# A change to a kernel

A Trainium2 kernel in Tile for eight cores. Each change is traced through the code before it is run; then its result is given, and at the end why.

## The inputs

From the reference program:

~~~python
kernel_name = 'mk_adj_resnorm_d2_adj_r2_be95af'
~~~

The reference program's inputs, by name, type and shape, before any split over the cores:

~~~text
x: bfloat16 [64, 128, 384]
adj: bfloat16 [64, 128, 128]
L0_gnn_W_left: bfloat16 [2, 384, 384]
L0_gnn_W_right: bfloat16 [2, 384, 384]
L0_gnn_W_lin: bfloat16 [2, 384, 384]
L0_gnn_b_lin: bfloat16 [2, 384]
L0_gnn_ln_a: bfloat16 [2, 384]
L0_gnn_ln_b: bfloat16 [2, 384]
L1_gnn_Wq: bfloat16 [384, 384]
L1_gnn_Wk: bfloat16 [384, 384]
L1_gnn_Wv: bfloat16 [384, 384]
L1_gnn_bv: bfloat16 [384]
L1_gnn_Wo: bfloat16 [384, 384]
L1_gnn_bo: bfloat16 [384]
~~~

## The kernel

This version passes the check below. Parts that the changes do not touch are left out, as marked.

~~~python
import math
from contextlib import ExitStack
from concourse import mybir
import concourse.tile as tile
from concourse.libnrt import PhysicalAddress, get_dma_mask_from_physical, logical_to_physical_core_id
BF = mybir.dt.bfloat16
F32 = mybir.dt.float32
AF = mybir.ActivationFunctionType
OP = mybir.AluOpType
CORES = ("core_a", "core_b", "hbm")
H = 384
NB = 8
SIZES = (1,) * 8
NS = len(SIZES)
SAFE = (1e-24, 1e24)
SAFE_ADJ = 20.0
FIRST = [sum(SIZES[:s]) for s in range(NS)]
WHERE = [(s, b) for s in range(NS) for b in range(SIZES[s])]
TEMPER_INV = float(1.0 / (384.0 ** 0.5))
SCALE = float(384.0 ** -0.5)
BESSEL = float((384.0 / 383.0) ** 0.5)
ROOT = float(384.0 ** -0.5)
LOGK = -22.0
KS = float(math.exp(LOGK))
LAT = {"ALL": 0.0, "PE": 197.0, "ACT": 155.0, "DVE": 135.0, "POOL": 85.0, "SP": 1300.0, "DMA": 0.0}
STAGGER = 2000.0
TURN_Z = (4, 5, 6, 7)
TURN_X = (0, 1, 2, 3, 4)
BANKS = {"b": 8}
BIAS = {"DVE": 100.0, "POOL": -200.0}
def input_shard_spec():
    return {"x": (CORES, None, None), "adj": (CORES, None, None)}
class Task:
    __slots__ = ("eng", "fn", "deps", "acq", "rel", "s", "succ", "cp", "ndep", "ready", "idx")
    def __init__(self, eng, fn, deps, acq, rel, s, ready, idx):
        self.eng, self.fn, self.acq, self.rel, self.s, self.ready, self.idx = eng, fn, acq, rel, s, ready, idx
        self.deps = [d for d in deps if d is not None]
        self.succ, self.cp, self.ndep = [], 0.0, len(self.deps)
        for d in self.deps:
            d.succ.append(self)
class Plan:
    def __init__(self):
        self.tasks = []
        self.busy = {}
    def add(self, eng, fn, deps=(), acq=None, rel=None, s=0, ready=0.0):
        t = Task(eng if isinstance(eng, dict) else dict([eng]), fn, deps, acq, rel, s, ready, len(self.tasks))
        self.tasks.append(t)
        return t
    def run(self):
        for t in reversed(self.tasks):
# ... lines 51 to 54 left out
        left = len(self.tasks)
# ... lines 56 to 91 left out
        return max(v for k, v in free.items() if k != "SP")
def mm(n, k=1):
    return k * (0.515 * n + 3.0)
def act(n, ptr=0, sb=False):
    return 0.833 * n + (92.0 if sb else 50.0) + 93.0 * ptr
def dve(n, x=1.0):
    return 1.04 * n / x + 65.0
def kernel(tc: tile.TileContext, ins: dict, outs: list) -> None:
    nc = tc.nc
    out = outs[0]
    V, S, G, PE = nc.vector, nc.scalar, nc.gpsimd, nc.tensor
    plan = Plan()
    add = plan.add
    with ExitStack() as es:
        cst = es.enter_context(tc.sbuf_pool(name="cst", bufs=1))
        big = es.enter_context(tc.sbuf_pool(name="big", bufs=1))
        wk = es.enter_context(tc.sbuf_pool(name="wk", bufs=4))
        sm = es.enter_context(tc.sbuf_pool(name="sm", bufs=8))
        ps = es.enter_context(tc.psum_pool(name="ps", bufs=8))
        def bank(shape, dt=F32):
            return ps.tile(shape, dt, name="bk", tag="b", bufs=8)
        x_sb = cst.tile([128, NB, H], BF, name="x_sb")
        adj_sb = cst.tile([128, NB, 128], BF, name="adj_sb")
        w = {}
        at = {}
        xin = ins["x"].rearrange("b p f -> p b f")
        ain = ins["adj"].rearrange("b p f -> p b f")
        queue = {"sp": 80.0, "act": 80.0, "pool": 2600.0, "gen": 0.0, "dma": 0.0, "done": []}
        def arrive(key, busy, eng=None, turn=False):
            done = queue["done"]
            if eng is nc.gpsimd:
# ... lines 123 to 136 left out
        def span(s):
            return slice(FIRST[s], FIRST[s] + SIZES[s])
        def after(key, b0, b1):
            for b in range(b0, b1):
                at["%s%d" % (key, b)] = at[key]
        def load_w(key, src, eng):
            w[key] = cst.tile([128, 3, H], BF, name="w_" + key)
            eng.dma_start(out=w[key][:], in_=src.rearrange("(c p) h -> p c h", p=128))
            arrive(key, 880, eng)
        def load_bc(key, src, eng):
            w[key] = cst.tile([128, H], BF, name="w_" + key)
            eng.dma_start(out=w[key][:], in_=src.rearrange("(o f) -> o f", o=1).broadcast_to([128, H]))
            arrive(key, 273, eng)
        def load_col(key, dst, src, eng):
            eng.dma_start(out=dst, in_=src.rearrange("(c p) -> p c", p=128), allow_slow_non_contiguous=True)
            arrive(key, 168, eng)
        def load_x(b0, b1):
            nc.sync.dma_start(out=x_sb[:, b0:b1], in_=xin[:, b0:b1])
            arrive("x", 290 * (b1 - b0))
            after("x", b0, b1)
        def per_stream(name, shape):
            return [big.tile(shape(SIZES[s]), BF, name="%s%d" % (name, s)) for s in range(NS)]
        hl = per_stream("hl", lambda g: [128, g, H + 1])
        vv = per_stream("vv", lambda g: [128, g, 12, 33])
        hT = per_stream("hT", lambda g: [128, 3, g * 128])
        gT = per_stream("gT", lambda g: [128, 3, 2, g * 128])
        qk = per_stream("qk", lambda g: [128, 3, 2, g * 128])
        xT = cst.tile([128, 3, NB * 128], BF, name="xT")
        adjT = cst.tile([128, NB, 128], BF, name="adjT")
        M2 = cst.tile([128, NB, 2, 128], BF, name="M2")
        EA = cst.tile([128, NB, 128], BF, name="EA")
        x1 = per_stream("x1", lambda g: [128, g, H])
        sends = [big.tile([128, H], BF, name="sd%d" % b) for b in range(NB)]
        wT = {}
        def load_wT(key, src):
            wT[key] = cst.tile([128, 3, H], BF, name="wT_" + key)
            nc.sync.dma_start_transpose(out=wT[key][:], in_=src[:, :])
            arrive("T" + key, 1008, None, True)
        def load_xT(b0, b1, eng):
            eng.dma_start_transpose(out=xT[:, :, b0 * 128:b1 * 128], in_=ins["x"][b0:b1].rearrange("b p f -> (b p) f"))
            arrive("xT", 336 * (b1 - b0), eng, True)
            after("xT", b0, b1)
        groups_a = ((0, 4), (4, 8))
        def load_aT(g, eng):
            b0, b1 = groups_a[g]
            eng.dma_start_transpose(out=adjT[:, b0:b1].rearrange("p b n -> p (b n)"), in_=ins["adj"][b0:b1].rearrange("b p f -> (b p) f"))
            arrive("aT%d" % g, 112 * (b1 - b0), eng, True)
        def load_a(g, eng):
            b0, b1 = groups_a[g]
            eng.dma_start(out=adj_sb[:, b0:b1], in_=ain[:, b0:b1])
            arrive("adj%d" % g, 182 * (b1 - b0), eng)
        abT = cst.tile([128, 2, 3], BF, name="abT")
        bvT = cst.tile([128, 3], BF, name="bvT")
        ident = cst.tile([128, 128], BF, name="ident")
        G.memset(ident[:], 1.0)
        half = cst.tile([128, 2], F32, name="half")
        nhalf = cst.tile([128, 3], F32, name="nhalf")
        G.memset(half[:], 0.5)
        logk = cst.tile([128, 1], F32, name="logk")
        G.memset(logk[:], LOGK)
        G.memset(nhalf[:, 0:2], -0.5)
        G.memset(nhalf[:, 2:3], -1.0)
        for s in range(NS):
            G.memset(hl[s][:, :, H:H + 1], 1.0)
            G.memset(vv[s][:, :, :, 32:33], 1.0)
        heat = bank([128, 128])
        for _ in range(30):
            PE.matmul(heat[:], lhsT=ident[:], rhs=ident[:], start=True, stop=True)
        G.affine_select(out=ident[:], in_=ident[:], compare_op=OP.is_equal, fill=0.0, base=0, pattern=[[-1, 128]], channel_multiplier=1)
        load_xT(0, 1, nc.sync)
        load_w("L0", ins["L0_gnn_W_left"][0], nc.scalar)
        load_w("R0", ins["L0_gnn_W_right"][0], nc.scalar)
        load_xT(1, 3, nc.sync)
        load_a(0, nc.gpsimd)
        load_aT(0, nc.sync)
        load_wT("N0", ins["L0_gnn_W_lin"][0])
        load_bc("bl0", ins["L0_gnn_b_lin"][0], nc.gpsimd)
        load_xT(3, 8, nc.sync)
        load_a(1, nc.gpsimd)
        load_aT(1, nc.sync)
        load_col("aT", abT[:, 0], ins["L0_gnn_ln_a"][0], nc.gpsimd)
        load_col("bT", abT[:, 1], ins["L0_gnn_ln_b"][0], nc.gpsimd)
        load_w("L1", ins["L0_gnn_W_left"][1], nc.sync)
        load_w("R1", ins["L0_gnn_W_right"][1], nc.sync)
        load_wT("N1", ins["L0_gnn_W_lin"][1])
        load_bc("bl1", ins["L0_gnn_b_lin"][1], nc.sync)
        load_bc("a1", ins["L0_gnn_ln_a"][1], nc.sync)
        load_bc("b1", ins["L0_gnn_ln_b"][1], nc.sync)
        load_x(0, 2)
        load_wT("q", ins["L1_gnn_Wq"])
        load_wT("k", ins["L1_gnn_Wk"])
        load_x(2, 8)
        load_wT("v", ins["L1_gnn_Wv"])
        load_wT("o", ins["L1_gnn_Wo"])
        load_col("bv", bvT[:], ins["L1_gnn_bv"], nc.sync)
        load_bc("bo", ins["L1_gnn_bo"], nc.sync)
        load_bc("bvr", ins["L1_gnn_bv"], nc.sync)
        abF = cst.tile([128, 2, 3], F32, name="abF")
        def copy(e, o, i):
            if e == "ACT":
                S.copy(out=o, in_=i)
            elif e == "DVE":
                V.tensor_copy(out=o, in_=i)
            else:
                G.tensor_copy(out=o, in_=i)
        def shift_x(e):
            G.dma_start(out=x_sb[:], in_=ins["L0_gnn_ln_b"][1].rearrange("(o q f) -> o q f", o=1, q=1).broadcast_to([128, NB, H]), accum_op=OP.add)
        xb_t = add(("POOL", 1050), shift_x, ready=max(at["x0"], at["x7"]))
        xb_t = add(("DMA", 5000), None, [xb_t])
        ab_t = add(("DVE", 70), lambda e: V.tensor_copy(out=abF[:], in_=abT[:]), ready=at["bT"])
        nb1 = cst.tile([128, H], BF, name="nb1")
        nb1_t = add(("DVE", 170), lambda e: V.tensor_scalar(out=nb1[:], in0=w["b1"][:], scalar1=-1.0, scalar2=None, op0=OP.mult), ready=at["b1"])
        omean = cst.tile([128, 4], F32, name="omean")
        def o_mean(e):
            for c in range(3):
                junk = wk.tile([128, H], BF, name="junk", bufs=2)
                S.activation(out=junk[:], in_=wT["o"][:, c, :], func=AF.Identity, scale=1.0 / H, accum_out=omean[:, c:c + 1])
        def bo_mean(e):
            junk = wk.tile([128, H], BF, name="junk", bufs=2)
            S.activation(out=junk[:], in_=w["bo"][:], func=AF.Identity, scale=1.0 / H, accum_out=omean[:, 3:4])
        def o_center(e):
            for c in range(3):
                (V if e == "DVE" else G).tensor_scalar(out=wT["o"][:, c, :], in0=wT["o"][:, c, :], scalar1=omean[:, c:c + 1], scalar2=None, op0=OP.subtract)
# ... lines 260 to 263 left out
        rep = cst.tile([128, 3, 128], BF, name="rep")
        rep_t = add(("DVE", 470), lambda e: V.tensor_copy(out=rep[:], in_=bvT[:].rearrange("p (c o) -> p c o", o=1).broadcast_to([128, 3, 128])), ready=at["bv"])
        def bo_pe(e):
            bob["p"] = p = bank([128, H])
            for c in range(3):
                PE.matmul(p[:], lhsT=rep[:, c, :], rhs=wT["o"][:, c, :], start=(c == 0), stop=(c == 2))
        bo_p = add(("PE", mm(H, 3)), bo_pe, [rep_t, oc_t], acq=("b", 1), ready=max(at["bo"], at["To"]), s=9000.0)
        bo_t = add(("DVE", dve(H)), lambda e: V.scalar_tensor_tensor(out=w["bo"][:], in0=bob["p"][:], scalar=omean[:, 3:4], in1=w["bo"][:], op0=OP.subtract, op1=OP.add), [bo_p, bm_t], rel=("b", 1))
        def tok_transpose(s, src_fn, deps, evac, ready=0.0):
            box = {}
            def pe(e):
                box["t"] = t = bank([128, 3, SIZES[s] * 128], BF)
                for c in range(3):
                    for b in range(SIZES[s]):
                        PE.transpose(t[:, c, b * 128:(b + 1) * 128], src_fn(b, c), ident[:])
            p = add(("PE", mm(128, 3 * SIZES[s])), pe, deps, acq=("b", 1), s=FIRST[s] * STAGGER, ready=ready)
            return evac(box, p)
        masks = []
        for g, (b0, b1) in enumerate(groups_a):
            n = (b1 - b0) * 128
            bb = slice(b0, b1)
            m0 = add(("POOL", 110 + 0.95 * n), lambda e, bb=bb, b0=b0, b1=b1: G.affine_select(out=M2[:, bb, 0, :], in_=adjT[:, bb], compare_op=OP.is_ge, fill=0.0, base=0, pattern=[[0, b1 - b0], [-1, 128]], channel_multiplier=1), ready=at["aT%d" % g])
            m1 = add(("POOL", 110 + 0.95 * n), lambda e, bb=bb, b0=b0, b1=b1: G.affine_select(out=M2[:, bb, 1, :], in_=adj_sb[:, bb], compare_op=OP.is_gt, fill=0.0, base=0, pattern=[[0, b1 - b0], [1, 128]], channel_multiplier=-1), ready=at["adj%d" % g])
            ea = add(("ACT", act(n, 0, True)), lambda e, bb=bb: S.activation(out=EA[:, bb], in_=adjT[:, bb], func=AF.Exp), s=12000.0, ready=at["aT%d" % g])
            masks.append((m0, m1, ea))
        def stream(s):
            GB = SIZES[s]
            TOK = GB * 128
            bs = range(GB)
            T = lambda eng, fn, deps=(), **k: add(eng, fn, deps, s=FIRST[s] * STAGGER, **k)
            ht = []
            htr = max(at["xT%d" % b] for b in range(FIRST[s], FIRST[s] + SIZES[s]))
            mine = [masks[g] for g, (b0, b1) in enumerate(groups_a) if b0 < FIRST[s] + GB and FIRST[s] < b1]
            mt = [m for g in mine for m in g[:2]]
            ea = [g[2] for g in mine]
            tok0 = slice(FIRST[s] * 128, (FIRST[s] + GB) * 128)
            hsrc = lambda l: xT[:, :, tok0] if l == 0 else hT[s][:]
            for l in range(2):
                gt = []
                for hc in range(3):
                    box = {}
                    def g_pe(e, hc=hc, box=box, l=l):
                        box["p"] = p = bank([128, 2, TOK])
                        for side, key in enumerate(("L%d" % l, "R%d" % l)):
                            for oc in range(3):
                                PE.matmul(p[:, side], lhsT=w[key][:, oc, hc * 128:(hc + 1) * 128], rhs=hsrc(l)[:, oc, :], start=(oc == 0), stop=(oc == 2))
                    p = T(("PE", mm(TOK, 6)), g_pe, ht, acq=("b", 1), ready=max(at["R%d" % l], htr))
                    gt.append(T({"ACT": act(2 * TOK), "DVE": dve(2 * TOK)}, lambda e, hc=hc, box=box: copy(e, gT[s][:, hc], box["p"][:]), [p], rel=("b", 1)))
                hlt = []
                for b in bs:
                    box = {}
                    def h_pe(e, b=b, box=box, l=l):
                        box["p"] = p = bank([128, H])
                        for hc in range(3):
                            PE.matmul(p[:], lhsT=hsrc(l)[:, hc, b * 128:(b + 1) * 128], rhs=wT["N%d" % l][:, hc, :], start=(hc == 0), stop=(hc == 2))
                    p = T(("PE", mm(H, 3)), h_pe, ht, acq=("b", 1), ready=max(at["TN%d" % l], htr))
                    hlt.append(T(("DVE", dve(H)), lambda e, b=b, box=box, l=l: V.tensor_tensor(out=hl[s][:, b, 0:H], in0=box["p"][:], in1=w["bl%d" % l][:], op=OP.add), [p], rel=("b", 1), ready=at["bl%d" % l]))
                st = {}
                def u_pe(e, st=st, l=l):
                    st["u"] = up = bank([128, GB, 2, 128])
                    for b in bs:
                        for hc in range(3):
                            PE.matmul(up[:, b], lhsT=hsrc(l)[:, hc, b * 128:(b + 1) * 128], rhs=gT[s][:, hc, :, b * 128:(b + 1) * 128], start=(hc == 0), stop=(hc == 2))
                def prod(e, st=st):
                    st["prod"] = t = wk.tile([128, GB, 2, 128], BF, name="prod")
                    V.tensor_tensor(out=t[:], in0=st["u"][:], in1=M2[:, span(s)], op=OP.mult)
                def usum(e, st=st):
                    st["us"] = t = wk.tile([128, GB, 128], BF, name="us")
                    eng = V if e == "DVE" else G
                    eng.tensor_tensor(out=t[:], in0=st["prod"][:, :, 0, :], in1=st["prod"][:, :, 1, :], op=OP.add)
                def uexp(e, st=st):
                    st["ex"] = t = wk.tile([128, GB, 128], BF, name="ex")
                    S.activation(out=t[:], in_=st["us"][:], func=AF.Exp, scale=TEMPER_INV, bias=logk[:])
                def emul(e, st=st):
                    st["eT"] = t = wk.tile([128, GB, 128], BF, name="eT")
                    eng = V if e == "DVE" else G
                    eng.tensor_tensor(out=t[:], in0=st["ex"][:], in1=adjT[:, span(s)], op=OP.mult)
# ... lines 341 to 347 left out
                for b in bs:
                    def c_pe(e, b=b, st=st):
                        st["c"][b] = c = bank([128, H + 1])
                        PE.matmul(c[:], lhsT=st["eT"][:, b, :], rhs=hl[s][:, b, :], start=True, stop=True)
                    def c_st(e, b=b, st=st):
                        if st["mv"][0] is None:
                            st["mv"][0] = sm.tile([128, GB, 2], F32, name="mv")
                            st["den"][0] = sm.tile([128, GB], F32, name="den")
                        c = st["c"][b]
                        q = sm.tile([128, 6], F32, name="st")
                        V.bn_stats(out=q[:], in_=c[:, 0:H])
                        V.bn_aggr(out=st["mv"][0][:, b, :], in_=q[:])
                        V.tensor_scalar(out=st["den"][0][:, b:b + 1], in0=c[:, H:H + 1], scalar1=1e-10 * KS, scalar2=1e-3, op0=OP.add, op1=OP.mult)
                    p = T(("PE", mm(H)), c_pe, [et, hlt[b]], acq=("b", 1))
                    ln.append(T(("DVE", 732), c_st, [p]))
                def powr(e, st=st):
                    st["sd"] = t = sm.tile([128, GB], F32, name="sdv")
                    G.tensor_tensor(out=t[:], in0=st["mv"][0][:, :, 1], in1=half[:, 0:GB], op=OP.pow)
                def small(e, st=st):
                    rr = sm.tile([128, GB], F32, name="rr")
                    st["r"] = r = sm.tile([128, GB], F32, name="r")
                    st["nb"] = nb = sm.tile([128, GB], F32, name="nb")
                    if e == "DVE":
                        V.scalar_tensor_tensor(out=rr[:], in0=st["sd"][:], scalar=BESSEL, in1=st["den"][0][:], op0=OP.mult, op1=OP.add)
                        V.reciprocal(out=r[:], in_=rr[:])
                        V.scalar_tensor_tensor(out=nb[:], in0=st["mv"][0][:, :, 0], scalar=-1.0, in1=r[:], op0=OP.mult, op1=OP.mult)
                    else:
                        G.tensor_scalar(out=rr[:], in0=st["sd"][:], scalar1=BESSEL, scalar2=st["den"][0][:], op0=OP.mult, op1=OP.add)
                        G.tensor_tensor(out=r[:], in0=rr[:], in1=nhalf[:, 2:3], op=OP.pow)
                        G.tensor_scalar(out=nb[:], in0=st["mv"][0][:, :, 0], scalar1=r[:], scalar2=-1.0, op0=OP.mult, op1=OP.mult)
# ... lines 378 to 380 left out
                for b in bs:
                    def zf(e, b=b, st=st):
                        st["z"][b] = z = wk.tile([128, H], BF, name="z", bufs=10)
                        if e == "ACT":
                            S.activation(out=z[:], in_=st["c"][b][:, 0:H], func=AF.Identity, scale=st["r"][:, b:b + 1], bias=st["nb"][:, b:b + 1])
                        else:
                            V.tensor_scalar(out=z[:], in0=st["c"][b][:, 0:H], scalar1=st["r"][:, b:b + 1], scalar2=st["nb"][:, b:b + 1], op0=OP.mult, op1=OP.add)
                    zt.append(T({"ACT": act(H, 2), "DVE": 585}, zf, [p], rel=("b", 1)))
                if l == 0:
                    def relu(box, p):
                        r = []
                        for c in range(3):
                            r.append(T(("ACT", act(TOK, 2)), lambda e, c=c: S.activation(out=hT[s][:, c, :], in_=box["t"][:, c, :], func=AF.Relu, scale=abF[:, 0, c:c + 1], bias=abF[:, 1, c:c + 1]), [p, ab_t], rel=("b", 1) if c == 2 else None))
                        return r
                    if s in TURN_Z:
                        def turn(e, st=st):
                            nc.sync.dma_start_transpose(out=hT[s][:], in_=st["z"][0][:])
# ... lines 398 to 403 left out
            xs = [x_sb[:, FIRST[s] + b, :] for b in bs]
            f = {"mv": [None]}
            ln = []
            for b in bs:
                z = lambda b=b, st=st: st["z"][b]
                def m1f(e, z=z):
                    (V if e == "DVE" else G).tensor_tensor(out=z()[:], in0=z()[:], in1=w["a1"][:], op=OP.mult)
                def a1f(e, z=z):
                    V.tensor_tensor(out=z()[:], in0=z()[:], in1=nb1[:], op=OP.max)
                def resid(e, z=z, b=b):
                    (V if e == "DVE" else G).tensor_tensor(out=xs[b], in0=z()[:], in1=xs[b], op=OP.add)
                def stats(e, b=b):
                    if f["mv"][0] is None:
                        f["mv"][0] = sm.tile([128, GB, 2], F32, name="mvx")
                    q = sm.tile([128, 6], F32, name="st")
                    V.bn_stats(out=q[:], in_=xs[b])
                    V.bn_aggr(out=f["mv"][0][:, b, :], in_=q[:])
                p = T({"DVE": dve(H, 2), "POOL": 866}, m1f, [zt[b]], ready=at["b1"])
                p = T(("DVE", dve(H, 2)), a1f, [p, nb1_t])
                p = T({"DVE": dve(H, 2), "POOL": 866}, resid, [p, xb_t])
                ln.append(T(("DVE", 671), stats, [p]))
            def pw(e):
                f["r"] = r = sm.tile([128, GB], F32, name="rx")
                G.tensor_scalar(out=r[:], in0=f["mv"][0][:, :, 1], scalar1=1e-5, scalar2=None, op0=OP.add)
                G.tensor_tensor(out=r[:], in0=r[:], in1=nhalf[:, 0:GB], op=OP.pow)
            p = T(("POOL", 740 + 160 * GB), pw, ln)
            x1t = []
            for b in bs:
                x1t.append(T({"DVE": 290}, lambda e, b=b: (V if e == "DVE" else G).tensor_scalar(out=x1[s][:, b, :], in0=xs[b], scalar1=f["mv"][0][:, b, 0:1], scalar2=f["r"][:, b:b + 1], op0=OP.subtract, op1=OP.mult), [p]))
            trp = []
            def ev(box, p):
                trp.append(p)
                return [T({"DVE": dve(3 * TOK, 2), "ACT": act(3 * TOK)}, lambda e: copy(e, hT[s][:], box["t"][:]), [p], rel=("b", 1))]
            if s in TURN_X:
                trp.append(T(("SP", 1250), lambda e: nc.sync.dma_start_transpose(out=hT[s][:], in_=x1[s][:, 0, :]), x1t))
                ht = trp
                turned.append(trp[0])
            else:
                ht = tok_transpose(s, lambda b, c: x1[s][:, b, c * 128:(c + 1) * 128], x1t, ev)
            x1b = [T({"POOL": 866, "DVE": dve(H, 2)}, lambda e, b=b: (V if e == "DVE" else G).tensor_tensor(out=x1[s][:, b, :], in0=x1[s][:, b, :], in1=w["bo"][:], op=OP.add), [trp[0], bo_t]) for b in bs]
            qkt = []
            for c in range(3):
                box = {}
                def qk_pe(e, c=c, box=box):
                    box["p"] = p = bank([128, 2, TOK])
                    for i, key in enumerate("qk"):
                        for hc in range(3):
                            PE.matmul(p[:, i], lhsT=wT[key][:, hc, c * 128:(c + 1) * 128], rhs=hT[s][:, hc, :], start=(hc == 0), stop=(hc == 2))
                p = T(("PE", mm(TOK, 6)), qk_pe, ht, acq=("b", 1), ready=at["Tk"])
                qkt.append(T({"ACT": act(2 * TOK), "DVE": dve(2 * TOK)}, lambda e, c=c, box=box: copy(e, qk[s][:, c], box["p"][:]), [p], rel=("b", 1)))
            vt = []
            for b in bs:
                box = {}
                def v_pe(e, b=b, box=box):
                    box["p"] = p = bank([128, 12, 32])
                    for hc in range(3):
                        PE.matmul(p[:], lhsT=hT[s][:, hc, b * 128:(b + 1) * 128], rhs=wT["v"][:, hc, :], start=(hc == 0), stop=(hc == 2))
                p = T(("PE", mm(H, 3)), v_pe, ht, acq=("b", 1), ready=at["Tv"])
                vt.append(T({"ACT": act(H), "DVE": dve(H)}, lambda e, b=b, box=box: copy(e, vv[s][:, b, :, 0:32], box["p"][:]), [p], rel=("b", 1)))
            for b in bs:
                held.append(attn(s, b, qkt, vt[b], ea, x1b[b]))
        def attn(s, b, qkt, vt, ea, x1b):
            T = lambda eng, fn, deps=(), **k: add(eng, fn, deps, s=(FIRST[s] + b) * STAGGER, **k)
            tk = slice(b * 128, (b + 1) * 128)
            d = {}
            def s_pe(e):
                d["banks"] = banks = [bank([128, 3, 128]) for _ in range(4)]
                for c in range(3):
                    for j in range(4):
                        pr = slice(32 * j, 32 * j + 32)
                        PE.matmul(banks[j][:, c, :], lhsT=qk[s][pr, c, 1, tk], rhs=qk[s][pr, c, 0, tk], start=True, stop=True)
            sp = T(("PE", 305), s_pe, qkt, acq=("b", 4))
            pt = []
            for j in range(4):
                def ex(e, j=j):
                    if "P" not in d:
                        d["P"] = wk.tile([128, 4, 3, 128], BF, name="P")
                    S.activation(out=d["P"][:, j], in_=d["banks"][j][:], func=AF.Exp, scale=SCALE)
                pt.append(T(("ACT", act(H)), ex, [sp], rel=("b", 1)))
            pmt = []
            for j in (0, 2):
                def pm(e, j=j):
                    Pf = d["P"][:, j:j + 2].rearrange("p j c n -> p (j c) n")
                    V.tensor_tensor(out=Pf, in0=Pf, in1=EA[:, FIRST[s] + b, :].rearrange("p (o n) -> p o n", o=1).broadcast_to([128, 6, 128]), op=OP.mult)
                pmt.append(T(("DVE", 467), pm, pt[j:j + 2] + ea))
            def pv(e):
                d["o"] = o = bank([128, 12, 33])
                for c in range(3):
                    for j in range(4):
                        h = c * 4 + j
                        PE.matmul(o[:, h, :], lhsT=d["P"][:, j, c, :], rhs=vv[s][:, b, h, :], start=True, stop=True)
            p = T(("PE", 310), pv, pmt + [vt], acq=("b", 1))
            def nrm(e):
                rs = RS[:, FIRST[s] + b].rearrange("p (h o) -> p h o", o=1)
                V.reciprocal(out=rs, in_=d["o"][:, :, 32:33])
                d["on"] = o = wk.tile([128, 12, 32], BF, name="o")
                V.tensor_tensor(out=o[:], in0=d["o"][:, :, 0:32], in1=rs.broadcast_to([128, 12, 32]), op=OP.mult)
            p = nt = T(("DVE", 736), nrm, [p], rel=("b", 1))
            def tr(e):
                d["t"] = t = bank([128, 3, 128], BF)
                of = d["on"][:].rearrange("p h d -> p (h d)")
                for c in range(3):
                    PE.transpose(t[:, c, :], of[:, c * 128:(c + 1) * 128], ident[:])
            p = T(("PE", mm(128, 3)), tr, [p], acq=("b", 1))
            def oc(e):
                d["oT"] = o = wk.tile([128, 3, 128], BF, name="oT")
                copy(e, o[:], d["t"][:])
            p = T({"DVE": dve(H, 2), "ACT": act(H)}, oc, [p], rel=("b", 1))
            def wo(e):
                d["y"] = y = bank([128, H])
                PE.matmul(y[:], lhsT=ident[:], rhs=x1[s][:, b, :], start=True, stop=False)
            def wo2(e):
                y = d["y"]
                for c in range(3):
                    PE.matmul(y[:], lhsT=d["oT"][:, c, :], rhs=wT["o"][:, c, :], start=False, stop=(c == 2))
            q = T(("PE", mm(H)), wo, [nt, x1b], acq=("b", 1))
            p = T(("PE", mm(H, 3)), wo2, [p, q])
            def st(e):
                if e == "ACT":
                    d["var"] = v = sm.tile([128, 1], F32, name="vary")
                    junk = wk.tile([128, H], BF, name="junk", bufs=2)
                    S.activation(out=junk[:], in_=d["y"][:], func=AF.Square, scale=ROOT, accum_out=v[:])
                else:
                    mv = sm.tile([128, 2], F32, name="mvy")
                    q = sm.tile([128, 6], F32, name="st")
                    V.bn_stats(out=q[:], in_=d["y"][:])
                    V.bn_aggr(out=mv[:], in_=q[:])
                    d["var"] = mv[:, 1:2]
            p = T({"ACT": 465, "DVE": 667}, st, [p])
            def pw(e):
                d["r"] = r = sm.tile([128, 1], F32, name="ry")
                G.tensor_scalar(out=r[:], in0=d["var"][:], scalar1=1e-5, scalar2=None, op0=OP.add)
                G.tensor_tensor(out=r[:], in0=r[:], in1=nhalf[:, 0:1], op=OP.pow)
            p = T(("POOL", 790), pw, [p])
            def yf(e):
                if e == "ACT":
                    S.activation(out=sends[FIRST[s] + b][:], in_=d["y"][:], func=AF.Identity, scale=d["r"][:])
                else:
                    V.tensor_scalar(out=sends[FIRST[s] + b][:], in0=d["y"][:], scalar1=d["r"][:], scalar2=None, op0=OP.mult)
            return nt, T({"DVE": 530, "ACT": act(H, 1)}, yf, [p], rel=("b", 1))
        held = []
        turned = []
        RS = cst.tile([128, NB, 12], F32, name="RS")
        ones = cst.tile([128, 1], F32, name="ones")
        G.memset(ones[:], 1.0)
        amax = cst.tile([128, 1], F32, name="amax")
        rng = cst.tile([128, 2], F32, name="rng")
        def adj_range(e, g):
            b0, b1 = groups_a[g]
            V.tensor_reduce(out=rng[:, g:g + 1], in_=adj_sb[:, b0:b1].rearrange("p b n -> p (b n)"), axis=mybir.AxisListType.X, op=OP.max, apply_absolute_value=True)
        def adj_test(e):
            V.tensor_scalar(out=amax[:], in0=rng[:, 0:1], scalar1=rng[:, 1:2], scalar2=SAFE_ADJ, op0=OP.max, op1=OP.is_le)
        adj_r = [add(("DVE", 605), lambda e, g=g: adj_range(e, g), s=9000.0, ready=at["adj%d" % g] + 500.0) for g in range(2)]
        adj_ok = add(("DVE", 130), adj_test, adj_r, s=20000.0)
        def test(e):
            r = RS[:].rearrange("p b h -> p (b h)")
            t = sm.tile([128, 12 * NB], F32, name="ok", bufs=1)
            V.tensor_scalar(out=t[:], in0=r, scalar1=SAFE[0], scalar2=None, op0=OP.is_ge)
            V.scalar_tensor_tensor(out=t[:], in0=r, scalar=SAFE[1], in1=t[:], op0=OP.is_le, op1=OP.mult)
            V.scalar_tensor_tensor(out=t[:], in0=r, scalar=1.0 / 128.0, in1=t[:], op0=OP.not_equal, op1=OP.mult, accum_out=good[:])
        def total(e):
            fb["n"] = p = bank([1, 1])
            PE.matmul(p[:], lhsT=good[:], rhs=ones[:], start=True, stop=False)
            PE.matmul(p[:], lhsT=amax[:], rhs=ones[:], start=False, stop=True)
        def flag(e):
            V.tensor_scalar(out=bad[:], in0=fb["n"][:].broadcast_to([1, 16]), scalar1=128.0 * (12 * NB + 1) - 0.5, scalar2=None, op0=OP.is_lt)
        def tell(e):
            cc = chan["cc"]
            cc.remote_dma_broadcast_einops(bads[:], bad[:], remote_sem=cc.sems[NB], repeat="R p f -> S p R f")
            cc.wait_inc(cc.sems[NB], 16, acquire=[bads[:]])
        def worst(e):
            V.tensor_reduce(out=any_bad[:], in_=bads[:].rearrange("p r f -> p (r f)"), axis=mybir.AxisListType.X, op=OP.max)
        def guard(e):
            v = nc.values_load(any_bad[0:1, 0:1], min_val=0, max_val=1)
            fb["p"] = bank([128, 3, 128])
            fb["t"] = bank([128, 3, 128], BF)
            fb["y"] = bank([128, H])
            with tc.If(v == 1):
                for b in range(NB):
                    exact(b)
                resend()
        good = cst.tile([128, 1], F32, name="good")
        bad = cst.tile([1, 16], F32, name="bad")
        bads = cst.tile([1, 8, 16], F32, name="bads")
        any_bad = cst.tile([1, 1], mybir.dt.int32, name="any_bad")
        fb = {
            "o": cst.tile([128, 12, 32], BF, name="fb_o"),
            "a": cst.tile([128, 3, 128], F32, name="fb_a"),
            "e": cst.tile([128, 3, 128], BF, name="fb_e"),
            "x": cst.tile([128, 3, 128], BF, name="fb_x"),
            "b": cst.tile([128, 3, 32], BF, name="fb_b"),
            "s": [cst.tile([128, 3], F32, name="fb_s%d" % i) for i in range(5)],
            "mv": cst.tile([128, 2], F32, name="fb_mv"),
            "st": cst.tile([128, 6], F32, name="fb_st"),
            "r": cst.tile([128, 1], F32, name="fb_r"),
        }
        def exact(n):
            s, b = WHERE[n]
            tk = slice(b * 128, (b + 1) * 128)
            X = mybir.AxisListType.X
# ... lines 604 to 607 left out
            for j in range(4):
# ... lines 609 to 623 left out
                V.reciprocal(out=r[:], in_=sm_[:])
                V.scalar_tensor_tensor(out=mn[:], in0=pad[:], scalar=-1.0, in1=r[:], op0=OP.mult, op1=OP.mult)
                V.tensor_tensor(out=r[:], in0=r[:], in1=mn[:], op=OP.add)
                V.tensor_tensor(out=pe[:], in0=pe[:], in1=wide(r, 128), op=OP.mult)
                t = fb["t"]
                for c in range(3):
                    PE.transpose(t[:, c, :], pe[:, c, :], ident[:])
                et = fb["x"]
                S.copy(out=et[:], in_=t[:])
                q = fb["y"][:, 0:96].rearrange("p (c d) -> p c d", d=32)
                for c in range(3):
                    PE.matmul(q[:, c], lhsT=et[:, c, :], rhs=vv[s][:, b, c * 4 + j, 0:32], start=True, stop=True)
                pb = fb["b"]
                V.tensor_tensor(out=pb[:], in0=bvv[:, :, j, :], in1=wide(pad, 32), op=OP.mult)
                V.tensor_tensor(out=ov[:, :, j, :], in0=q, in1=pb[:], op=OP.subtract)
            project(n, o)
        def project(n, o):
            s, b = WHERE[n]
            t = fb["t"]
            of = o[:].rearrange("p h d -> p (h d)")
            for c in range(3):
                PE.transpose(t[:, c, :], of[:, c * 128:(c + 1) * 128], ident[:])
            oT = fb["x"]
            S.copy(out=oT[:], in_=t[:])
            y = fb["y"]
            PE.matmul(y[:], lhsT=ident[:], rhs=x1[s][:, b, :], start=True, stop=False)
            for c in range(3):
                PE.matmul(y[:], lhsT=oT[:, c, :], rhs=wT["o"][:, c, :], start=False, stop=(c == 2))
            mv = fb["mv"]
            q = fb["st"]
            V.bn_stats(out=q[:], in_=y[:])
            V.bn_aggr(out=mv[:], in_=q[:])
            r = fb["r"]
            G.tensor_scalar(out=r[:], in0=mv[:, 1:2], scalar1=1e-5, scalar2=None, op0=OP.add)
            G.tensor_tensor(out=r[:], in0=r[:], in1=nhalf[:, 0:1], op=OP.pow)
            V.tensor_scalar(out=sends[n][:], in0=y[:], scalar1=mv[:, 0:1], scalar2=r[:], op0=OP.subtract, op1=OP.mult)
        groups = [list(range(8))]
        o4 = out.rearrange("(r b) p f -> p r b f", r=8)
        rvs = [big.tile([128, 8, H], BF, name="rv%d" % b) for b in range(NB)]
        chan = {}
        again = nc.dram_tensor("again", [8, NB, 128, H], BF)
        def meet():
            chan["cc"] = chan["late"].enter_context(tc.collective(replica_groups=groups, shared_outs=[t[:] for t in rvs] + [bads[:], again[:]], sems=NB + 3))
        def route(arm):
            rank = arm.logical % 8
            phys = lambda r: logical_to_physical_core_id(arm.logical - rank + r, arm.node_id_4, trn_type="TRN2")
            if rank:
                pa = PhysicalAddress.from_phys(phys(0), node_id=arm.node_id_4)
                return rank, dict(pid=pa.pnc, routing_id=pa.rid, dma_engine_mask=get_dma_mask_from_physical(arm.pa.phys, phys(0)))
            return 0, sum(bin(get_dma_mask_from_physical(phys(r), arm.pa.phys)).count("1") for r in range(1, 8))
        def send(b):
            rv, mine = rvs[b], sends[b]
            cc = chan["cc"]
            parts = [(cc.sems[b], slice(0, 128))] if b < NB - 1 else [(cc.sems[b], slice(0, 64)), (cc.sems[NB + 2], slice(64, 128))]
            for arm in tc.SwitchCoreId([mybir.EngineType.Pool, mybir.EngineType.SP], n=128):
                rank, way = route(arm)
                if rank:
                    for sem, pr in parts:
                        cc.remote_dma(rv[pr, rank], mine[pr], remote_sem=sem, **way)
                else:
                    cc.wait_entry_barrier(synchronizes=[rv[:]])
                    nc.sync.dma_start(out=o4[:, 0, b, :], in_=mine[:])
                    for sem, pr in parts:
                        cc.wait_inc(sem, way, acquire=[rv[pr]])
                    for sem, pr in parts:
                        if len(parts) == 1:
                            nc.sync.dma_start(out=o4[:, 1:4, b, :], in_=rv[:, 1:4])
                            nc.sync.dma_start(out=o4[:, 4:8, b, :], in_=rv[:, 4:8])
                        else:
                            nc.sync.dma_start(out=o4[pr, 1:8, b, :], in_=rv[pr, 1:8])
        def resend():
            cc, sem = chan["cc"], chan["cc"].sems[NB + 1]
            for arm in tc.SwitchCoreId([mybir.EngineType.Pool, mybir.EngineType.SP], n=128):
                rank, way = route(arm)
                if rank:
                    for b in range(NB):
                        cc.remote_dma(again[rank, b], sends[b][:], remote_sem=sem, **way)
                else:
                    cc.wait_entry_barrier(synchronizes=[again[:]])
                    cc.wait_inc(sem, NB * way, acquire=[again[:]])
                    for b in range(NB):
                        nc.sync.dma_start(out=o4[:, 0, b, :], in_=sends[b][:])
                    for r in range(1, 8):
                        nc.sync.dma_start(out=out[r * NB:(r + 1) * NB].rearrange("b p f -> (b p f)"), in_=again[r].rearrange("b p f -> (b p f)"))
        for s in range(NS):
            stream(s)
        met = add(("POOL", 100), lambda e: meet(), turned + [held[0][0]])
        plan.busy["SP"] = queue["sp"]
        sent = [add(("POOL", 400), lambda e, b=b: send(b), [held[b][1], met], s=b * STAGGER - 20000.0) for b in range(NB)]
        p = add(("DVE", 700), test, [h[0] for h in held])
        p = add(("PE", 150), total, [p, adj_ok], acq=("b", 1))
        p = add(("DVE", 80), flag, [p], rel=("b", 1))
        p = add(("POOL", 700), tell, [p])
        p = add(("DVE", 200), worst, [p] + sent)
        add(("ALL", 850), guard, [p], acq=("b", 3), rel=("b", 3))
        ET = mybir.EngineType
        with tc.manual_schedule(engines={ET.PE, ET.Activation, ET.DVE, ET.Pool}):
            with ExitStack() as late:
# ... lines 722 to 724 left out
~~~

## The check

Each version is built for the chip and then run in the instruction-level simulator with its race detector on. The run must end, and the outputs must be finite and agree with the reference within bounds. A version can fail by a data race, a semaphore race, a deadlock, NaN or inf, wrong values, a read of memory that it has not written, or a refusal by the build. The simulator fills memory that was never written with NaN and refuses most reads of bytes that still belong to an earlier tile. Tile gives a tile its slot at its first write; tiles of one tag take their slots in the order in which the code first writes them, while other ready work may be reordered; a deadlock over slots is found when the kernel is built.

## Change 1, to the kernel above

~~~diff
--- before.py
+++ after.py
@@ -20,6 +20,7 @@
 SCALE = float(384.0 ** -0.5)
 BESSEL = float((384.0 / 383.0) ** 0.5)
 ROOT = float(384.0 ** -0.5)
+EPS2 = (0.061767578125, math.sqrt(384.0e-5 - 0.061767578125 ** 2))
 LOGK = -22.0
 KS = float(math.exp(LOGK))
 LAT = {"ALL": 0.0, "PE": 197.0, "ACT": 155.0, "DVE": 135.0, "POOL": 85.0, "SP": 1300.0, "DMA": 0.0}
@@ -165,7 +166,7 @@
         adjT = cst.tile([128, NB, 128], BF, name="adjT")
         M2 = cst.tile([128, NB, 2, 128], BF, name="M2")
         EA = cst.tile([128, NB, 128], BF, name="EA")
-        x1 = per_stream("x1", lambda g: [128, g, H])
+        x1 = per_stream("x1", lambda g: [128, g, H + 2])
         sends = [big.tile([128, H], BF, name="sd%d" % b) for b in range(NB)]
         wT = {}
         def load_wT(key, src):
@@ -197,14 +198,16 @@
         G.memset(nhalf[:, 0:2], -0.5)
         G.memset(nhalf[:, 2:3], -1.0)
         for s in range(NS):
+            for k in range(2):
+                G.memset(x1[s][:, :, H + k:H + k + 1], EPS2[k])
             G.memset(hl[s][:, :, H:H + 1], 1.0)
             G.memset(vv[s][:, :, :, 32:33], 1.0)
         heat = bank([128, 128])
         for _ in range(30):
             PE.matmul(heat[:], lhsT=ident[:], rhs=ident[:], start=True, stop=True)
         G.affine_select(out=ident[:], in_=ident[:], compare_op=OP.is_equal, fill=0.0, base=0, pattern=[[-1, 128]], channel_multiplier=1)
+        load_w("L0", ins["L0_gnn_W_left"][0], nc.sync)
         load_xT(0, 1, nc.sync)
-        load_w("L0", ins["L0_gnn_W_left"][0], nc.scalar)
         load_w("R0", ins["L0_gnn_W_right"][0], nc.scalar)
         load_xT(1, 3, nc.sync)
         load_a(0, nc.gpsimd)
@@ -300,14 +303,30 @@
             hsrc = lambda l: xT[:, :, tok0] if l == 0 else hT[s][:]
             for l in range(2):
                 gt = []
+                first = s == 0 and l == 0
+                boxes = [{} for _ in range(3)]
+                def g_half(e, hc, side, box, l=l):
+                    if side == 0:
+                        box["p"] = bank([128, 2, TOK])
+                    key = ("L%d" if side == 0 else "R%d") % l
+                    for oc in range(3):
+                        PE.matmul(box["p"][:, side], lhsT=w[key][:, oc, hc * 128:(hc + 1) * 128], rhs=hsrc(l)[:, oc, :], start=(oc == 0), stop=(oc == 2))
+                pre = []
+                if first:
+                    def left(e, boxes=boxes):
+                        for hc in range(3):
+                            g_half(e, hc, 0, boxes[hc])
+                    pre = [T(("PE", 963), left, [], acq=("b", 3), ready=max(at["L0"], htr))]
                 for hc in range(3):
-                    box = {}
-                    def g_pe(e, hc=hc, box=box, l=l):
-                        box["p"] = p = bank([128, 2, TOK])
-                        for side, key in enumerate(("L%d" % l, "R%d" % l)):
-                            for oc in range(3):
-                                PE.matmul(p[:, side], lhsT=w[key][:, oc, hc * 128:(hc + 1) * 128], rhs=hsrc(l)[:, oc, :], start=(oc == 0), stop=(oc == 2))
-                    p = T(("PE", mm(TOK, 6)), g_pe, ht, acq=("b", 1), ready=max(at["R%d" % l], htr))
+                    box = boxes[hc]
+                    def g_pe(e, hc=hc, box=box, first=first, g_half=g_half):
+                        if not first:
+                            g_half(e, hc, 0, box)
+                        g_half(e, hc, 1, box)
+                    if first:
+                        p = T(("PE", 200), g_pe, pre, ready=at["R0"])
+                    else:
+                        p = T(("PE", mm(TOK, 6)), g_pe, ht, acq=("b", 1), ready=max(at["R%d" % l], htr))
                     gt.append(T({"ACT": act(2 * TOK), "DVE": dve(2 * TOK)}, lambda e, hc=hc, box=box: copy(e, gT[s][:, hc], box["p"][:]), [p], rel=("b", 1)))
                 hlt = []
                 for b in bs:
@@ -429,18 +448,18 @@
             p = T(("POOL", 740 + 160 * GB), pw, ln)
             x1t = []
             for b in bs:
-                x1t.append(T({"DVE": 290}, lambda e, b=b: (V if e == "DVE" else G).tensor_scalar(out=x1[s][:, b, :], in0=xs[b], scalar1=f["mv"][0][:, b, 0:1], scalar2=f["r"][:, b:b + 1], op0=OP.subtract, op1=OP.mult), [p]))
+                x1t.append(T({"DVE": 290}, lambda e, b=b: (V if e == "DVE" else G).tensor_scalar(out=x1[s][:, b, 0:H], in0=xs[b], scalar1=f["mv"][0][:, b, 0:1], scalar2=f["r"][:, b:b + 1], op0=OP.subtract, op1=OP.mult), [p]))
             trp = []
             def ev(box, p):
                 trp.append(p)
                 return [T({"DVE": dve(3 * TOK, 2), "ACT": act(3 * TOK)}, lambda e: copy(e, hT[s][:], box["t"][:]), [p], rel=("b", 1))]
             if s in TURN_X:
-                trp.append(T(("SP", 1250), lambda e: nc.sync.dma_start_transpose(out=hT[s][:], in_=x1[s][:, 0, :]), x1t))
+                trp.append(T(("SP", 1250), lambda e: nc.sync.dma_start_transpose(out=hT[s][:], in_=x1[s][:, 0, 0:H]), x1t))
                 ht = trp
                 turned.append(trp[0])
             else:
                 ht = tok_transpose(s, lambda b, c: x1[s][:, b, c * 128:(c + 1) * 128], x1t, ev)
-            x1b = [T({"POOL": 866, "DVE": dve(H, 2)}, lambda e, b=b: (V if e == "DVE" else G).tensor_tensor(out=x1[s][:, b, :], in0=x1[s][:, b, :], in1=w["bo"][:], op=OP.add), [trp[0], bo_t]) for b in bs]
+            x1b = [T({"POOL": 866, "DVE": dve(H, 2)}, lambda e, b=b: (V if e == "DVE" else G).tensor_tensor(out=x1[s][:, b, 0:H], in0=x1[s][:, b, 0:H], in1=w["bo"][:], op=OP.add), [trp[0], bo_t]) for b in bs]
             qkt = []
             for c in range(3):
                 box = {}
@@ -510,37 +529,38 @@
                 copy(e, o[:], d["t"][:])
             p = T({"DVE": dve(H, 2), "ACT": act(H)}, oc, [p], rel=("b", 1))
             def wo(e):
-                d["y"] = y = bank([128, H])
+                d["y"] = y = bank([128, H + 2])
                 PE.matmul(y[:], lhsT=ident[:], rhs=x1[s][:, b, :], start=True, stop=False)
             def wo2(e):
                 y = d["y"]
                 for c in range(3):
-                    PE.matmul(y[:], lhsT=d["oT"][:, c, :], rhs=wT["o"][:, c, :], start=False, stop=(c == 2))
+                    PE.matmul(y[:, 0:H], lhsT=d["oT"][:, c, :], rhs=wT["o"][:, c, :], start=False, stop=(c == 2))
             q = T(("PE", mm(H)), wo, [nt, x1b], acq=("b", 1))
             p = T(("PE", mm(H, 3)), wo2, [p, q])
             def st(e):
-                if e == "ACT":
-                    d["var"] = v = sm.tile([128, 1], F32, name="vary")
-                    junk = wk.tile([128, H], BF, name="junk", bufs=2)
-                    S.activation(out=junk[:], in_=d["y"][:], func=AF.Square, scale=ROOT, accum_out=v[:])
-                else:
-                    mv = sm.tile([128, 2], F32, name="mvy")
-                    q = sm.tile([128, 6], F32, name="st")
-                    V.bn_stats(out=q[:], in_=d["y"][:])
-                    V.bn_aggr(out=mv[:], in_=q[:])
-                    d["var"] = mv[:, 1:2]
-            p = T({"ACT": 465, "DVE": 667}, st, [p])
+                d["var"] = v = sm.tile([128, 1], F32, name="vary")
+                junk = wk.tile([128, H + 2], BF, name="junk", bufs=2)
+                S.activation(out=junk[:], in_=d["y"][:], func=AF.Square, scale=ROOT, accum_out=v[:])
+            p = T(("ACT", 467), st, [p])
             def pw(e):
                 d["r"] = r = sm.tile([128, 1], F32, name="ry")
-                G.tensor_scalar(out=r[:], in0=d["var"][:], scalar1=1e-5, scalar2=None, op0=OP.add)
-                G.tensor_tensor(out=r[:], in0=r[:], in1=nhalf[:, 0:1], op=OP.pow)
-            p = T(("POOL", 790), pw, [p])
-            def yf(e):
-                if e == "ACT":
-                    S.activation(out=sends[FIRST[s] + b][:], in_=d["y"][:], func=AF.Identity, scale=d["r"][:])
-                else:
-                    V.tensor_scalar(out=sends[FIRST[s] + b][:], in0=d["y"][:], scalar1=d["r"][:], scalar2=None, op0=OP.mult)
-            return nt, T({"DVE": 530, "ACT": act(H, 1)}, yf, [p], rel=("b", 1))
+                G.tensor_tensor(out=r[:], in0=d["var"][:], in1=nhalf[:, 0:1], op=OP.pow)
+            p = T(("POOL", 505), pw, [p])
+            full = sends[FIRST[s] + b]
+            halves = (slice(0, 208), slice(208, H)) if FIRST[s] + b == NB - 1 else (slice(0, H),)
+            done = []
+            for k, cs in enumerate(halves):
+                n = cs.stop - cs.start
+                def yf(e, cs=cs):
+                    if e == "ACT":
+                        S.activation(out=full[:, cs], in_=d["y"][:, cs], func=AF.Identity, scale=d["r"][:])
+                    else:
+                        V.tensor_scalar(out=full[:, cs], in0=d["y"][:, cs], scalar1=d["r"][:], scalar2=None, op0=OP.mult)
+                both = {"DVE": dve(n) + 60.0, "ACT": act(n, 1)}
+                if len(halves) == 2:
+                    both = ("ACT", both["ACT"]) if k == 0 else ("DVE", both["DVE"])
+                done.append(T(both, yf, [p], rel=("b", 1) if k == 0 else None))
+            return nt, done
         held = []
         turned = []
         RS = cst.tile([128, NB, 12], F32, name="RS")
@@ -646,7 +666,7 @@
             oT = fb["x"]
             S.copy(out=oT[:], in_=t[:])
             y = fb["y"]
-            PE.matmul(y[:], lhsT=ident[:], rhs=x1[s][:, b, :], start=True, stop=False)
+            PE.matmul(y[:], lhsT=ident[:], rhs=x1[s][:, b, 0:H], start=True, stop=False)
             for c in range(3):
                 PE.matmul(y[:], lhsT=oT[:, c, :], rhs=wT["o"][:, c, :], start=False, stop=(c == 2))
             mv = fb["mv"]
@@ -702,14 +722,14 @@
                     cc.wait_entry_barrier(synchronizes=[again[:]])
                     cc.wait_inc(sem, NB * way, acquire=[again[:]])
                     for b in range(NB):
-                        nc.sync.dma_start(out=o4[:, 0, b, :], in_=sends[b][:])
+                        G.dma_start(out=o4[:, 0, b, :], in_=sends[b][:])
                     for r in range(1, 8):
-                        nc.sync.dma_start(out=out[r * NB:(r + 1) * NB].rearrange("b p f -> (b p f)"), in_=again[r].rearrange("b p f -> (b p f)"))
+                        G.dma_start(out=out[r * NB:(r + 1) * NB].rearrange("b p f -> (b p f)"), in_=again[r].rearrange("b p f -> (b p f)"))
         for s in range(NS):
             stream(s)
         met = add(("POOL", 100), lambda e: meet(), turned + [held[0][0]])
         plan.busy["SP"] = queue["sp"]
-        sent = [add(("POOL", 400), lambda e, b=b: send(b), [held[b][1], met], s=b * STAGGER - 20000.0) for b in range(NB)]
+        sent = [add(("POOL", 400), lambda e, b=b: send(b), held[b][1] + [met], s=b * STAGGER - 20000.0) for b in range(NB)]
         p = add(("DVE", 700), test, [h[0] for h in held])
         p = add(("PE", 150), total, [p, adj_ok], acq=("b", 1))
         p = add(("DVE", 80), flag, [p], rel=("b", 1))
~~~

### Trace

1. The hunks in order.
- `EPS2`: two new float constants.
- `x1`: row width goes from H to H + 2, one tile per stream in pool `big`.
- Setup: two `G.memset` calls per stream fill x1 columns 384 and 385. The load of `w["L0"]` moves from `nc.scalar` to `nc.sync`, ahead of `load_xT(0, 1)`.
- `stream`, layer loop: `g_pe` is split into `g_half`. For s = 0, l = 0 a new PE task `left` takes three banks (`acq=("b", 3)`), and `g_pe` then does side 1 only.
- x1 users: the normalise, the DMA transpose and the bo addition are narrowed to 0:H.
- `wo`: the bank has shape [128, H + 2]; `wo2` writes 0:H. `st` runs on ACT only, with junk [128, H + 2] under tag `junk`. `pw` loses its addition. `yf` is split into two column ranges for the last block and returns a list.
- `project`: x1 read narrowed to 0:H.
- `resend`: output DMAs move from `nc.sync` to `G`.
- `sent`: dependencies become `held[b][1] + [met]`.

2. `EPS2`. Does the pair give the epsilon that `pw` no longer adds? 0.061767578125 is 253/4096, which has eight significant bits and is exact in bf16. Its square is about 0.00381523, and 0.00384 minus that is 2.477e-5, with root about 0.004977. The two squares sum to 384e-5. `S.activation(... func=AF.Square, scale=ROOT, accum_out=v[:])` divides by 384, which yields var + 1e-5. Rounding the second constant to bf16 changes the sum negligibly. The mean is taken as zero, as the old ACT arm of `st` also took it, after `o_center` and the bo centring. The numbers agree.

3. x1 columns. Who writes 384:386 before `wo` reads `x1[s][:, b, :]`? The setup memset does, with k = 0 writing 384 and k = 1 writing 385, for every s. Later writers touch only 0:H, so the constants survive. Row bytes grow from 768 to 772, a few dozen bytes per tile after padding. The transpose source still begins at the tile's start and spans 384 contiguous bf16 elements in each partition, so its start alignment is unaltered.

4. The y bank. 386 fp32 values take 1544 bytes, within a 2 KiB bank. `wo` has `start=True` over all 386 columns; `wo2` then adds into 0:384. Columns 384:386 get no matmul with `stop=True`. Could that spoil the read? The Trainium skill's PSUM page says `last_mm` behaves as plain accumulation and that a synchronised read of a partial sum is allowed, so the data is right.

5. The `yf` split. For block 7, k = 0 is ACT on 0:208 and k = 1 is DVE on 208:384, and both read `d["y"]`. `rel=("b", 1)` sits on k = 0 only, so the plan's bank count may return the slot before the DVE read is emitted. A later bank user might then be placed ahead of that read. The scheduling lines in `run` are left out, so this stays only a possibility. `sent[7]` depends on both halves through `held[b][1] + [met]`, so the send sees all of `sends[7]`.

6. The split of `g_pe`, bank side. For the first group, `left` allocates `boxes[0..2]["p"]`, three banks, and the three gT copies release one each: three against three. Within a bank, side 0 finishes before side 1's `start=True`; clearing bits leaves finished data intact. The bank arithmetic holds.

7. The split of `g_pe`, names. When do these functions run, and with which bindings? `plan.add` stores `fn` in a `Task`. Execution must be later than `stream`: for example `send` uses `chan["cc"]`, which only the `meet` task sets, and that task needs `held[0][0]`. So every `stream` call has returned before any body runs.

8. `g_half` is defined inside `for l in range(2)` with `l=l` as a default. It is a local name of `stream` and is rebound on the second trip. `g_pe` captures it by value: `first=first, g_half=g_half`. `left` reads `def left(e, boxes=boxes):` and calls `g_half(e, hc, 0, boxes[hc])`; here `g_half` is a free name looked up when the call happens.

9. Run by hand for s = 0. At l = 0, g_half#0 has l = 0, and `left` is made with boxes#0. At l = 1, `first` is False, no new `left` is made, and `g_half` becomes g_half#1 with l = 1. `stream(0)` returns, and the cell holds g_half#1. Later `stream(1)` calls have their own cells and restore nothing.

10. When the task `left` runs, hc = 0, side = 0 enters g_half#1. It allocates the bank into boxes#0, and `key` is "L1". The matmul has `rhs=hsrc(l)[:, oc, :]` with l = 1, and `hsrc = lambda l: xT[:, :, tok0] if l == 0 else hT[s][:]` gives `hT[0]`. The same happens for hc = 1 and 2, nine matmuls in all.

11. Has anything written `hT[0]` by then? Setup memsets touch `hl`, `vv` and x1, not hT. Stream 0 is not in `TURN_Z`, so its layer-0 writer is `relu` through the transposed z. That chain begins with gT, whose copies wait on `g_pe`, which waits on `pre`, which is `left`. So every write of `hT[0]` is emitted after this read, on every schedule. `left` has an empty dependency list and nothing in it delays the read. The tile has had no first write and so has no slot with data.

12. If the read were let through, the bytes would be NaN filler, and NaN would go into gT[0] and onward. The first fault is the read itself.

13. Remaining places. The L0 load on `nc.sync` still precedes its nominal uses. `resend` on `G` moves between SBUF or DRAM and DRAM, legal for that queue, inside an arm that includes Pool. Tag `junk` takes the larger shape. None of these comes earlier than step 11.

14. Weighing. The late-bound `g_half` in `left` is certain and is met at the first layer of stream 0; the early bank release in step 5 is only possible and comes at the end. The forecast is a failure by reading `hT[0]` before anything has written it, with NaN as the less likely label.

Verdict before the run: it reads memory that it has not written, or goes out of bounds (chance of passing: 4 in 100).

### Result

The version read memory that it had not written, or went out of bounds.

~~~text
concourse.bass_interp.WorkerFailure: Worker process crashed during simulation: 1 (exit code 1), 2 (exit code 1), 3 (exit code 1), 4 (exit code 1), 5 (exit code 1), 6 (exit code 1), 7 (exit code 1), 8 (exit code 1)
Worker 1 raised RuntimeError: Attempt to read data for sbuf tensor hT0_127 (id: 24) accessed memory that's uninitialized
(The other workers' errors are in this exception's `raised`, and on stderr.)
~~~

## Trying a fix

Steps 8 to 11 found this fault: `left` looks up `g_half` only when it runs, by when the name holds the l = 1 version, so its matmuls read `hsrc(1)`, which is `hT[0]`. The message's `hT0_127` is that tile, still uninitialized. Binding `g_half` as a default of `left` cures it, as `g_pe` already does.

~~~diff
--- before.py
+++ after.py
@@ -314,5 +314,5 @@
                 pre = []
                 if first:
-                    def left(e, boxes=boxes):
+                    def left(e, boxes=boxes, g_half=g_half):
                         for hc in range(3):
                             g_half(e, hc, 0, boxes[hc])
~~~

With the default, `left` keeps the l = 0 function and reads `xT` and `w["L0"]`, both loaded before it. Three banks are taken and three released. What remains is what the first fault hid: the bank of block 7 is counted free at the first half of `yf`, the tile `x1` has rows of 772 bytes feeding a DMA transpose, and SBUF space is already settled since the build got through. The numbers of `EPS2` agree, so a pass is likely. Chance of passing: 77 in 100.

The patched version passed the check.

The pass confirms that the binding cures the fault: `left` now runs the layer-0 code, and the early side-0 matmuls stay. The default adds no ordering and gives up nothing. The patched version was not run on a chip. The run tested no hunk alone, so the early `rel` on the first half of block 7's `yf` is not proven; releasing after both halves would be safer. The printed code shows no other unbound `g_half`.

## Why change 1 failed

The deciding rule is Python's late binding of closures, seen in the code: a free name is resolved when the function is called, and `Plan.add` only stores it. Before the change, `g_pe` bound `l=l` itself and called no helper that a later trip rebinds. A chip would be harmed as well: the instruction itself names the wrong weights and operand, so side 0 of layer 0 would be computed from whatever bytes lay there (not run).

The trace in hindsight. Steps 8 to 11 decided it, and they hold. Step 7's example of `send` alone does not prove its conclusion; that `add` only stores the functions does more for it. Step 5's early release of the y bank rested on the unprinted part of `run`. The patched version keeps `rel=("b", 1) if k == 0 else None`, so its pass shows that no fault arose there in the simulator. The same pass settles the `EPS2` columns, the moved L0 load and the `resend` queue only as far as the check exercised them.

To carry over. When a loop body that builds deferred task functions is split into helpers, check that each deferred function binds the helper by value, as `g_pe` did with `g_half=g_half`, and not by a name that the next trip rebinds.
